# A change to a kernel

A Trainium2 kernel in raw Bass. Each change is traced through the code before it is run; then its result is given, and at the end why.

## The inputs

The reference program's inputs, by name, type and shape:

~~~text
x: float32 [6250, 128]
src: int32 [100000]
dst: int32 [100000]
L0_gnn_W: float32 [128, 128]
L0_gnn_att_src: float32 [8, 16]
L0_gnn_att_dst: float32 [8, 16]
L0_gnn_bias: float32 [128]
L0_gnn_bn_gamma: float32 [128]
L0_gnn_bn_beta: float32 [128]
L1_gnn_W: float32 [128, 128]
L1_gnn_b: float32 [128]
L1_gnn_gamma: float32 [128]
L1_gnn_beta: float32 [128]
L2_gnn_W_pre: float32 [256, 128]
L2_gnn_b_pre: float32 [128]
L2_gnn_W_post: float32 [1664, 128]
L2_gnn_b_post: float32 [128]
L2_gnn_W_lin: float32 [128, 128]
L2_gnn_b_lin: float32 [128]
L2_gnn_gamma: float32 [128]
L2_gnn_beta: float32 [128]
L3_gnn_W_l: float32 [128, 128]
L3_gnn_b_l: float32 [128]
L3_gnn_W_r: float32 [128, 128]
L3_gnn_b_r: float32 [128]
L3_gnn_att: float32 [128]
L3_gnn_bias: float32 [128]
~~~

## The kernel

This version passes the check below. Parts that the changes do not touch are left out, as marked.

~~~python
import concourse.bass as bass
from concourse import mybir
from contextlib import ExitStack
import math
F32, I32, BF16 = mybir.dt.float32, mybir.dt.int32, mybir.dt.bfloat16
ALU, ACT, AX = mybir.AluOpType, mybir.ActivationFunctionType, mybir.AxisListType
P = 128
D = 128
N = 6250
E = 100000
TILES = -(-N // P)
LAST = N - (TILES - 1) * P
CHUNKS = -(-E // P)
# ... lines 14 to 16 left out
GROUPS = -(-(CHUNKS + TILES - 1) // GROUP)
STEPS = GROUPS * GROUP
IT = -(-(STEPS + GROUP) // P)
SPAD = IT * P
SLOTS = GROUP * P
# ... lines 22 to 27 left out
SRC_ROWS = 125
SRC_COLS = E // SRC_ROWS
COUNTED = 16
# ... lines 31 to 33 left out
CH = 4
NCH = -(-TILES // CH)
PNA_PARTS = 13
def whole_program_tensors(nc, ctx):
    g = {}
    def sb(name, shape, dt):
        g[name] = ctx.enter_context(nc.sbuf_tensor(name, shape, dt))
    g["gathered"] = [ctx.enter_context(nc.semaphore(f"gathered{b}")) for b in range(4)]
# ... lines 42 to 54 left out
    sb("end_idx", [P, TILES], I32)
# ... lines 56 to 62 left out
    sb("WF", [P, PNA_PARTS, D], F32)
# ... lines 64 to 89 left out
def wait_alone(eng, sem, value, stood):
    if isinstance(value, int) and value <= 0:
        return
    eng.wait_ge(sem, value)
    if not isinstance(value, int):
        eng.sem_inc(stood, 1)
# ... lines 96 to 131 left out
def build_steps(nc, g, x, src, dst, w):
    with ExitStack() as ctx:
        def sb(name, shape, dt):
            return ctx.enter_context(nc.sbuf_tensor(name, shape, dt))
        sem = Semaphores(nc, ctx, "")
# ... lines 137 to 145 left out
        before = sb("before", [P, IT, SPAD], BF16)
# ... lines 147 to 167 left out
        part = sb("part", [SRC_ROWS, SRC_COLS], I32)
# ... lines 169 to 229 left out
        with nc.Block() as block:
            @block.gpsimd
            def _(pool):
# ... lines 233 to 248 left out
                for k in range(IT):
                    pool.indirect_dma_start(
                        out=edges[:, k, :], out_offset=None, in_=g["step_rows"][:, :],
                        in_offset=bass.IndirectOffsetOnAxis(ap=chunk_i[:, k:k + 1], axis=0)).then_inc(gathered, 16)
# ... lines 253 to 256 left out
            def _(sp):
# ... lines 258 to 263 left out
                sp.dma_start(tail[0:1, 0:TAIL], src[FULL * P:E].unsqueeze(0)).then_inc(tail_in, 16)
                sp.dma_start(tail[0:1, P:P + TAIL], dst[FULL * P:E].unsqueeze(0)).then_inc(tail_in, 16)
# ... lines 266 to 272 left out
                sp.dma_start(last_dst[FULL - whole * P:CHUNKS - whole * P, whole:whole + 1],
                             dst[E - 1:E].unsqueeze(0)).then_inc(last_in, 16)
# ... lines 275 to 282 left out
                sp.dma_start(g["keys"][0:P].unsqueeze(0), padrow[:]).then_inc(keys_out, 16)
                sp.dma_start(g["keys"][P + SPAD * P:2 * P + SPAD * P].unsqueeze(0), padrow[:]).then_inc(keys_out, 16)
# ... lines 285 to 294 left out
            def _(act):
# ... lines 296 to 301 left out
                for k in range(PNA_PARTS):
                    turned_in(k)
                    act.wait_ge(w_product, k + 1)
                    nc.scalar.copy(g["WF"][:, k, :], ps_t[:, 2, 0:D]).then_inc(w_done, 1)
# ... lines 306 to 311 left out
                nc.scalar.activation(g["b3"][:, D:D + 1], ps_t[:, 2, 1:2], ACT.Copy, scale=SLOPE).then_inc(w_done, 1)
# ... lines 313 to 316 left out
            def _(dve):
# ... lines 318 to 326 left out
                def tell_apart():
                    V.tensor_copy(iota_rep[:], ints[0:SRC_ROWS, 0:P].unsqueeze(2).to_broadcast([SRC_ROWS, P, COUNTED])).then_inc(split, 1)
                    dve.wait_ge(raw_in, 16)
                    V.tensor_single_scalar(part[:], raw[:], P - 1, op=ALU.bitwise_and).then_inc(split, 1)
                    dve.wait_ge(split, 2)
                    V.tensor_copy(lo_f[:], part[:]).then_inc(split, 1)
                    dve.wait_ge(split, 3)
                    V.tensor_single_scalar(part[:], raw[:], 7, op=ALU.logical_shift_right).then_inc(split, 1)
                    dve.wait_ge(split, 4)
                    V.tensor_copy(hi_f[:], part[:]).then_inc(split, 1)
                counts_made = [0]
                def onehot(count):
                    for i in range(counts_made[0], counts_made[0] + count):
                        cols = slice(i * COUNTED, (i + 1) * COUNTED)
# ... lines 341 to 401 left out
                V.tensor_tensor(v[:], key[:], key[:, :, 0:1].to_broadcast([P, IT, P]), ALU.is_equal).then_inc(first_step, 1)
                dve.wait_ge(first_step, 3)
                V.tensor_tensor(v[:], v[:], carried_own[:].unsqueeze(2).to_broadcast([P, IT, P]), ALU.mult).then_inc(first_step, 1)
# ... lines 405 to 412 left out
                for k in range(IT):
                    dve.wait_ge(counted, 2 + k)
                    cols = slice(k * P, (k + 1) * P)
# ... lines 416 to 423 left out
            def _(pe):
# ... lines 425 to 467 left out
                nc.tensor.matmul(ps_t[:, 2, 1:2], b_l[:].to_broadcast([D, P]), g["att"][:], start=True, stop=True).then_inc(w_product, 1)
# ... lines 469 to 483 left out
def per_feature(v, tiles=TILES):
    return v.unsqueeze(1).to_broadcast([P, tiles, v.shape[1]])
def norm_matmul(nc, g, name, H, W, NC, evacuate, loads=(), stores=(), column=None):
# ... lines 487 to 489 left out
    with ExitStack() as ctx:
        sem = Semaphores(nc, ctx, name)
# ... lines 492 to 494 left out
        if W is not None:
            HT = ctx.enter_context(nc.sbuf_tensor(name + "_ht", [P, TG, P], F32))
            TP = ctx.enter_context(nc.psum_tensor(name + "_tp", [P, 2, 2, 512], F32))
            OP = ctx.enter_context(nc.psum_tensor(name + "_op", [P, len(banks), 512], F32))
# ... lines 499 to 511 left out
        def tiles(i):
            return slice(i * TG, (i + 1) * TG)
# ... lines 514 to 603 left out
class ResidualNorm:
    def __init__(self, nc, g, ctx, name, norm, ch, products, rows_ring, residual=True):
# ... lines 606 to 608 left out
        def sb(n, shape, dt=F32):
            return ctx.enter_context(nc.sbuf_tensor(name + n, shape, dt))
        self.sem = sem = Semaphores(nc, ctx, name)
# ... lines 612 to 650 left out
    def tiles(self, j):
        return slice(j * self.ch, min((j + 1) * self.ch, TILES))
    def width(self, j):
        return min((j + 1) * self.ch, TILES) - j * self.ch
    def cols(self, j):
        return slice(j * self.ch * P, min((j + 1) * self.ch, TILES) * P)
# ... lines 657 to 665 left out
        V = self.nc.vector
# ... lines 667 to 679 left out
    def apply(self, act, j):
        act.wait_ge(self.col_ready, 1)
        cols = self.UT[:, self.cols(j)]
        self.nc.scalar.activation(cols, cols, ACT.Relu, bias=self.shf[:], scale=self.scl[:]).then_inc(self.applied, 1)
# ... lines 684 to 690 left out
    def add(self, dve, j):
        X = self.g["X"][:, self.tiles(j), :].rearrange("p t d -> p (t d)")
        dve.wait_ge(self.tb_done, j + 1)
        self.nc.vector.tensor_tensor(X, self.TB[:, j % 2, 0:self.width(j) * P], X, ALU.add).then_inc(self.x_in, 1)
    def statistics(self, dve, j):
        V = self.nc.vector
# ... lines 697 to 705 left out
    def row_root(self, pool, j):
# ... lines 707 to 710 left out
        pool.tensor_tensor(rstd, rstd, self.g["mhalf"][:, 0:self.width(j)], ALU.pow).then_inc(self.root, 1)
# ... lines 712 to 725 left out
    def add_rows(self, pool, j):
        X = self.g["X"][:, self.tiles(j), :]
        pool.wait_ge(self.h_done, j + 1)
        pool.tensor_tensor(X, X, self.H[:, j % self.R, 0:self.width(j), :], ALU.add).then_inc(self.xh_done, 1)
# ... lines 730 to 735 left out
    def turned_in(self, act, j, out=None):
# ... lines 737 to 740 left out
        self.nc.scalar.copy(out, self.TP[:, j % 2, 0:self.width(j) * P].rearrange("p (u n) -> p u n", n=P)).then_inc(self.ht_in, 1)
class Count:
    def __init__(self, eng, sem, before):
        self.eng, self.sem, self.n = eng, sem, before
# ... lines 745 to 748 left out
def gather_step(g, pool, table, out, step, gathered):
    pool.indirect_dma_start(out=out, out_offset=None, in_=table,
                            in_offset=bass.IndirectOffsetOnAxis(ap=g["src_idx"][:, step:step + 1], axis=0)).then_inc(gathered, 16)
# ... lines 752 to 754 left out
class SoftmaxParts:
    def __init__(self, nc, g, ctx, name, heads, ACC, scaled, onehot_type=F32):
# ... lines 757 to 759 left out
        def sb(n, shape, dt=F32):
            return ctx.enter_context(nc.sbuf_tensor(name + n, shape, dt))
        self.sem = sem = Semaphores(nc, ctx, name)
        self.LR = sb("LR", [P, 2, SLOTS], BF16)
        self.MS = sb("MS", [heads, 2, SLOTS], BF16)
# ... lines 765 to 785 left out
        self.masks_in = [sem(f"masks_in{b}") for b in range(2)]
        self.start = sem("start")
        self.stood = sem("stood")
# ... lines 789 to 811 left out
    def rows_in(self, sp):
        def locrow(k, c):
            sp.dma_start(self.LR[:, c, :], self.g["row_loc"][bass.ds(k * SLOTS, SLOTS)].partition_broadcast(P)).then_inc(self.locrow_in[c], 16)
        def body(k, i, b):
# ... lines 816 to 820 left out
            for t, row in ((self.MS, "row_start"), (self.ME, "row_end")):
                sp.dma_start(t[:, c, :], self.g[row][bass.ds(k * SLOTS, SLOTS)].partition_broadcast(self.heads)).then_inc(self.masks_in[c], 16)
        in_groups_of_four(sp, body)
    def prepare(self, dve):
        V = self.nc.vector
# ... lines 826 to 832 left out
        V, c = self.nc.vector, b % 2
# ... lines 834 to 837 left out
    def node_slots(self, act, k, i, b, read):
# ... lines 839 to 842 left out
        self.nc.scalar.activation(self.SQ[:], self.LR[:, c, :], ACT.Square, bias=self.g["iota_col"][:], scale=-1.0).then_inc(self.sq_done, 1)
        wait_alone(act, self.sq_done, k + 1, self.stood)
        wait_alone(act, read, k - 1, self.stood)
        self.nc.scalar.activation(self.ST[:, c, :], self.SQ[:], ACT.Relu, bias=self.g["ones"][:, 0:1], scale=-1.0).then_inc(self.st_done, 1)
    def running_maxima(self, dve, k, i, b):
        V, p = self.nc.vector, b % 2
        last, CM, drop = self.last, self.CM, self.drop
        dve.wait_ge(self.masks_in[p], 32 * (2 * i + b // 2 + 1))
        dve.wait_ge(self.scores_done, k + 1)
        V.tensor_tensor_scan(out=self.ET[:], data0=self.MS[:, p, :], data1=self.ET[:],
                             initial=last[:, 1 - p:2 - p], op0=ALU.add, op1=ALU.max).then_inc(self.maxima_step, 1)
        dve.wait_ge(self.lf_done, k + 1)
        V.tensor_scalar(self.OH[:], self.g["iota_row"][0:self.heads, :], self.LF[:, p:p + 1], None, ALU.is_equal)
        V.tensor_scalar(self.cont[:], self.MS[:, p, 0:1], -0.5, None, ALU.is_ge).then_inc(self.maxima_step, 1)
        dve.wait_ge(self.maxima_step, 3 * k + 2)
        V.tensor_tensor_scan(out=CM[:, ::-1], data0=self.ME[:, p, ::-1], data1=self.ET[:, ::-1],
                             initial=-BIG, op0=ALU.add, op1=ALU.max).then_inc(self.cm_step, 1)
        V.tensor_copy(last[:, p:p + 1], self.ET[:, SLOTS - 1:SLOTS]).then_inc(self.cm_done, 1)
# ... lines 861 to 864 left out
    def edge_nodes(self, k, b):
        self.nc.scalar.copy(self.LOC[:, b, :], self.g["loc"][:, bass.ds(k * GROUP, GROUP)]).then_inc(self.loc_in, 1)
# ... lines 867 to 877 left out
        V, h = self.nc.vector, self.heads
# ... lines 879 to 886 left out
    def accumulate(self, dve, k, tiles, between=()):
# ... lines 888 to 893 left out
        V, ACC, R, h = self.nc.vector, self.ACC, self.R, self.heads
# ... lines 895 to 897 left out
        for cols in self.scaled:
# ... lines 899 to 915 left out
    def close(self, dve):
        dve.wait_ge(self.acc_done, self.changes * GROUPS + 1)
# ... lines 918 to 921 left out
def gat_pass(nc, g, table, destination, ACC):
    heads, hd, AC = HEADS, HF, ACC.shape[2]
    WC = D + heads
    with ExitStack() as ctx:
        def sb(n, shape, dt=F32):
            return ctx.enter_context(nc.sbuf_tensor("e0_" + n, shape, dt))
        parts = SoftmaxParts(nc, g, ctx, "e0_", heads, ACC, (slice(0, D), slice(D, WC)), BF16)
        sem = parts.sem
        G = sb("G", [P, 4, GROUP, WC])
        S = sb("S", [P, 2, GROUP, P])
# ... lines 932 to 954 left out
        with nc.Block() as block:
# ... lines 956 to 962 left out
            def _(act):
# ... lines 964 to 968 left out
                def onehots(k, b):
# ... lines 970 to 978 left out
                    nc.scalar.activation(S[:, b % 2], APART[:], ACT.Relu, bias=g["ones"][:, 0:1], scale=-1.0).then_inc(s_done, 1)
# ... lines 980 to 991 left out
            def _(dve):
# ... lines 993 to 1015 left out
                def score_sums(k, i, b, part):
# ... lines 1017 to 1019 left out
                    else:
                        dve.wait_ge(summed, 3 * k + part)
# ... lines 1022 to 1098 left out
def gatv2_pass(nc, g, table, minus_xr, ACC, att):
    AC = D + 1
    HALF = GROUP // 2
    with ExitStack() as ctx:
        def sb(n, shape, dt=F32):
            return ctx.enter_context(nc.sbuf_tensor("v_" + n, shape, dt))
        sem = Semaphores(nc, ctx, "v_")
# ... lines 1106 to 1110 left out
        MS = sb("MS", [GROUP, 2, P], BF16)
# ... lines 1112 to 1115 left out
        S = sb("S", [P, 2, GROUP, P])
        RH = sb("RH", [P, GROUP, AC])
        PW = sb("PW", [P, 2 * GROUP])
        cols = sb("cols", [P, GROUP])
# ... lines 1120 to 1126 left out
        own = sb("own", [GROUP, P])
# ... lines 1128 to 1140 left out
        last_row, before = ROWS[0:1, 160:160 + GROUP], ROWS[0:GROUP, 192:193]
# ... lines 1142 to 1144 left out
        masks_in = [sem(f"masks_in{c}") for c in range(2)]
# ... lines 1146 to 1148 left out
        stood = sem("stood")
# ... lines 1150 to 1180 left out
        with nc.Block() as block:
# ... lines 1182 to 1190 left out
            def _(sp):
# ... lines 1192 to 1195 left out
                def body(k, i, b):
                    c = b % 2
                    wait(sp, st_done, k - 1)
                    sp.dma_start(LR[:, c, :], g["row_loc"][bass.ds(k * SLOTS, SLOTS)].partition_broadcast(P)).then_inc(locrow_in[c], 16)
                    wait(sp, drop_done, k - 1)
                    for t, row in ((MS, "row_start"), (ME, "row_end"), (MF, "row_first")):
                        sp.dma_start(t[:, c, :], g[row][bass.ds(k * SLOTS, SLOTS)].rearrange("(s e) -> s e", e=P)).then_inc(masks_in[c], 16)
                in_groups_of_four(sp, body)
            @block.scalar
            def _(act):
# ... lines 1206 to 1210 left out
                def node_slots(k, i, b):
# ... lines 1212 to 1215 left out
                    nc.scalar.activation(SQ[:], LR[:, c, :], ACT.Square, bias=g["iota_col"][:], scale=-1.0).then_inc(sq_done, 1)
                    wait_alone(act, sq_done, k + 1, stood)
                    wait_alone(act, nx_done, 2 * (k - 1), stood)
                    nc.scalar.activation(ST[:, c, :], SQ[:], ACT.Relu, bias=g["ones"][:, 0:1], scale=-1.0).then_inc(st_done, 1)
# ... lines 1220 to 1228 left out
                def weighted_rows(k, b):
# ... lines 1230 to 1233 left out
                    for s in range(GROUP):
                        wait_alone(act, mm_done, GROUP * (k - 1) + s + 1, stood)
                        nc.scalar.activation(RH[:, s, :], G[:, b, s, 0:AC], ACT.Copy, scale=PW[:, s:s + 1]).then_inc(rh_done, 1)
# ... lines 1237 to 1252 left out
            def _(dve):
# ... lines 1254 to 1273 left out
                def maxima_in_steps(k, i, b):
                    c = b % 2
                    dve.wait_ge(masks_in[c], 48 * (2 * i + b // 2 + 1))
# ... lines 1277 to 1285 left out
                def over_steps(k, i, b):
# ... lines 1287 to 1293 left out
                    V.tensor_tensor_scan(out=state[:, lo + 1:lo + 1 + GROUP], data0=whole[:, bass.ds(k * GROUP, GROUP)], data1=last_row,
                                         initial=state[:, lo:lo + 1], op0=ALU.add, op1=ALU.max).then_inc(state_done, 1)
                def maxima(k, b):
# ... lines 1297 to 1299 left out
                    V.scalar_tensor_tensor(CM[:], MF[:, c, :], before, own[:], ALU.add, ALU.max).then_inc(cm_done, 1)
# ... lines 1301 to 1303 left out
                def columns_out(k, b):
                    dve.wait_ge(columns_done, k + 1)
                    V.tensor_tensor(cols[:], columns, G[:, b, :, D + 1], ALU.add).then_inc(cols_in, 1)
                def factors_of_nodes(k, b):
                    dve.wait_ge(pw_done, k + 1)
                    V.tensor_tensor(R[:, b % 2, :], PW[:, GROUP:2 * GROUP], others[:, bass.ds(k * GROUP, GROUP)], ALU.max).then_inc(r_done, 1)
                def tiles_of(k):
                    return load_tiles(nc, mybir.EngineType.DVE, g["tile_row"], k * GROUP, GROUP)
                def add(k, b, tiles, steps):
                    if steps[0] == 0:
                        dve.wait_ge(r_done, k + 1)
                    for s in steps:
                        dst = ACC[:, bass.ds(tiles[s], 1), :].rearrange("p o c -> p (o c)")
# ... lines 1317 to 1345 left out
                add(GROUPS - 1, GROUPS - 1, tiles_of(GROUPS - 1), range(GROUP))
                dve.wait_ge(acc_done, PARTS + 1 + GROUP * GROUPS)
            @block.tensor
            def _(pe):
                def tiles_of(k):
                    return load_tiles(nc, mybir.EngineType.PE, g["tile_row"], k * GROUP, GROUP)
                def destinations(k, b, tiles, h):
# ... lines 1353 to 1356 left out
                    for s in range(HALF):
                        step = h * HALF + s
                        for part in range(3):
                            ins = nc.tensor.matmul(NX[:, s * P:(s + 1) * P],
                                                   XR[:, bass.ds(tiles[step], 1), part, :].rearrange("p o d -> p (o d)"),
                                                   ST[:, b % 2, step * P:(step + 1) * P], start=(part == 0), stop=(part == 2))
# ... lines 1363 to 1376 left out
                def step_scores(k):
                    wait_alone(pe, cols_in, k + 1, stood)
                    nc.tensor.transpose(scores, cols[:], g["eye"][:]).then_inc(sc_done, 1)
# ... lines 1380 to 1385 left out
                def turn_weights(k):
# ... lines 1387 to 1389 left out
                    nc.tensor.matmul(factors, fac[:].to_broadcast([GROUP, P]), g["eye"][0:GROUP, 0:GROUP], start=True, stop=True)
# ... lines 1391 to 1410 left out
                def body(k, i, b):
# ... lines 1412 to 1424 left out
                    if not (isinstance(k, int) and k >= GROUPS - 2):
# ... lines 1426 to 1430 left out
                    if not (isinstance(k, int) and k >= GROUPS - 2):
                        destinations(k + 2, b, tiles, 0)
                in_groups_of_four(pe, body)
                sums(GROUPS - 1, GROUPS - 1, range(GROUP))
        sem.clear()
        for b in range(4):
            g["rows_gathered"][b] += 16 * GROUP * (GROUPS // 4)
def sum_pass(nc, g, table, ACC):
# ... lines 1439 to 1441 left out
    with ExitStack() as ctx:
        sem = Semaphores(nc, ctx, name)
        G = ctx.enter_context(nc.sbuf_tensor(name + "G", [P, 2, GROUP, AC], F32))
        S = ctx.enter_context(nc.sbuf_tensor(name + "S", [P, 2, GROUP, P], F32))
        steps = ctx.enter_context(nc.sbuf_tensor(name + "steps", [P, SPAD], I32))
        ends = ctx.enter_context(nc.sbuf_tensor(name + "ends", [P, SPAD, 2], F32))
# ... lines 1448 to 1451 left out
        stood = sem("p_stood")
# ... lines 1453 to 1460 left out
        with nc.Block() as block:
            @block.gpsimd
            def _(pool):
                for k in range(GROUPS):
# ... lines 1465 to 1470 left out
            def _(act):
                act.wait_ge(ends_made, 2)
                def body(k, i, b):
                    wait_alone(act, mm_done, k - 1, stood)
                    nc.scalar.copy(G[:, b, :, D + 1:AC], ends[:, bass.ds(k * GROUP, GROUP), :]).then_inc(ends_in, 1)
                in_groups_of_two(act, body)
            @block.vector
            def _(dve):
                V = nc.vector
                def add(k, b):
                    tiles = load_tiles(nc, mybir.EngineType.DVE, g["tile_row"], k * GROUP, GROUP)
                    dve.wait_ge(mm_done, k + 1)
                    for s, t in enumerate(tiles):
                        dst = ACC[:, bass.ds(t, 1), :].rearrange("p o c -> p (o c)")
# ... lines 1485 to 1490 left out
                V.tensor_scalar(ends[:, :, 1], g["loc_end"][:], 0.0, g["iota_col"][:], ALU.is_ge, ALU.mult).then_inc(ends_made, 1)
                dve.wait_ge(numbered, 1)
                V.scalar_tensor_tensor(ends[:, :, 0], g["loc_end"][:], 0.0, steps[:], ALU.is_ge, ALU.mult).then_inc(ends_made, 1)
                dve.wait_ge(nodes_in, 1)
                def body(k, i, b):
                    wait(dve, mm_done, k - 1)
                    V.tensor_tensor(S[:, b], *onehot_rows(NODES, g["loc"], k), ALU.is_equal).then_inc(s_done, 1)
                    if not (isinstance(k, int) and k == 0):
                        add(k - 1, 1 - b)
                in_groups_of_two(dve, body)
                add(GROUPS - 1, 1)
                dve.wait_ge(acc_done, GROUP * GROUPS + 1)
            @block.tensor
            def _(pe):
                pe.wait_ge(start, 1)
                def body(k, i, b):
                    wait(pe, acc_done, 1 + GROUP * (k - 1) if not isinstance(k, int) or k >= 2 else 0)
# ... lines 1508 to 1516 left out
        for b in range(2):
            g["rows_gathered"][b] += 16 * GROUP * (GROUPS // 2)
def moments_pass(nc, g, table, extremes, ACC):
# ... lines 1520 to 1522 left out
    with ExitStack() as ctx:
        def sb(n, shape, dt=F32):
            return ctx.enter_context(nc.sbuf_tensor(name + n, shape, dt))
        sem = Semaphores(nc, ctx, name)
# ... lines 1527 to 1533 stand in the diff
        zero = sb("zero", [P, 2 * D])
        GT = ctx.enter_context(nc.psum_tensor(name + "GT", [P, SLOTS], F32))
        BK = ctx.enter_context(nc.psum_tensor(name + "BK", [P, 2, 512], F32))
        OUT = ctx.enter_context(nc.psum_tensor(name + "OUT", [P, 3, 512], F32))
# ... lines 1538 to 1544 stand in the diff
        start = sem("start")
        gt_done = sem("gt_done")
        mn_done = sem("mn_done")
        scanned = sem("scanned")
# ... lines 1549 to 1554 left out
        with nc.Block() as block:
            @block.gpsimd
            def _(pool):
                for k in range(GROUPS):
                    wait(pool, pair_done, (k - Q + 1) * PAIRS)
                    for s in range(GROUP):
                        gather_step(g, pool, table[:, :], G[:, k % Q, s, :], k * GROUP + s, gathered[k % Q])
            @block.sync
# ... lines 1563 to 1577 stand in the diff
                sp.wait_ge(zero_stored, 16)
                for c in range(2):
                    for q in range(PAIRS):
                        sp.wait_ge(stored[c][q], 16 * (GROUPS // 2))
# ... lines 1582 to 1590 stand in the diff
                    nc.scalar.activation(SQ[:, b % 2], G[:, b], ACT.Square).then_inc(sq_done, 1)
                def back(k, i, b):
                    for q in range(PAIRS):
                        wait_alone(act, bk_done, PAIRS * k + q + 1, stood)
                        if not (isinstance(k, int) and k < 2):
                            wait_alone(act, stored[b % 2][q], 16 * (2 * i + b // 2), stood)
                        nc.scalar.copy(XB[:, b % 2, q], BK[:, q % 2, :].rearrange("p (s c) -> p s c", s=2)).then_inc(xb_done, 1)
                def body(k, i, b):
                    squares(k, i, b)
                    back(k, i, b)
                    if not (isinstance(k, int) and k >= GROUPS - 2):
# ... lines 1602 to 1606 left out
            def _(dve):
# ... lines 1608 to 1610 left out
                def add(k, tiles, pairs):
                    for q in pairs:
                        dve.wait_ge(pair_done, PAIRS * k + q + 1)
                        for s in (2 * q, 2 * q + 1):
                            dst = ACC[:, bass.ds(tiles[s], 1), :].rearrange("p o c -> p (o c)")
                            dve.wait_ge(acc_done, k * GROUP + s + 1)
                            V.tensor_tensor(dst, dst, OUT[:, q % 3, (s % 2) * 2 * D:(s % 2 + 1) * 2 * D], ALU.add).then_inc(acc_done, 1)
                V.memset(XT[:, 1, 0, SLOTS - 1:SLOTS], BIG).then_inc(start, 1)
                V.memset(XT[:, 1, 1, SLOTS - 1:SLOTS], -BIG).then_inc(start, 1)
                V.tensor_copy(NODES[:], g["iota_row"][:]).then_inc(start, 1)
                V.memset(zero[:], 0.0).then_inc(start, 1)
                V.memset(ACC[:], 0.0).then_inc(acc_done, 1)
                dve.wait_ge(start, 4)
                def body(k, i, b):
# ... lines 1625 to 1635 stand in the diff
                    if not is_first(k):
                        add(k - 1, tiles, (0,))
                    wait(dve, pair_done, PAIRS * (k - 1))
                    V.tensor_tensor(S[:, c], *onehot_rows(NODES, g["loc"], k), ALU.is_equal).then_inc(s_done, 1)
# ... lines 1640 to 1642 left out
                add(GROUPS - 1, tiles_of(GROUPS - 1), range(PAIRS))
                dve.wait_ge(acc_done, GROUP * GROUPS + 1)
            @block.tensor
            def _(pe):
                def turn(k, i, b):
                    wait(pe, scanned, 2 * k)
# ... lines 1649 to 1652 left out
                def turn_back(k, c, q):
                    pe.wait_ge(scanned, 2 * k + 2)
# ... lines 1655 to 1688 left out
                sums(GROUPS - 1, Q - 1, range(PAIRS))
        sem.clear()
        for b in range(Q):
            g["rows_gathered"][b] += 16 * GROUP * (GROUPS // Q)
def gat_to_gcn(nc, g, ACC, XPA, H0):
    with ExitStack() as ctx:
        def sb(n, shape):
            return ctx.enter_context(nc.sbuf_tensor("f0_" + n, shape, F32))
        st = ResidualNorm(nc, g, ctx, "r0_", 0, CH, False, 4)
        sem = st.sem
# ... lines 1699 to 1709 left out
        with nc.Block() as block:
# ... lines 1711 to 1741 left out
            def _(pe):
                for j in range(st.n):
                    wait(pe, st.ut_in, j - 1)
                    pe.wait_ge(own_scaled, j + 1)
                    for u in range(st.width(j)):
# ... lines 1747 to 1754 left out
            def _(dve):
# ... lines 1756 to 1760 left out
                c.then(V.tensor_tensor(r[:], big, none[:].unsqueeze(2).to_broadcast(th), ALU.add))
# ... lines 1762 to 1773 left out
                def by_head(rows, weight, j, done):
                    heads = rows[:, st.tiles(j), 0:D].rearrange("p t (h f) -> p t h f", h=HEADS)
                    V.tensor_tensor(heads, heads, weight[:, st.tiles(j), :].unsqueeze(3).to_broadcast([P, st.width(j), HEADS, HF]),
# ... lines 1777 to 1785 left out
                for j in range(st.n + 3):
# ... lines 1787 to 1792 left out
                    if i >= 0:
                        dve.wait_ge(st.h_done, i + 1)
                        V.tensor_tensor(T[:, st.tiles(i), :], st.H[:, i % st.R, 0:st.width(i), :],
                                        g["rs_out"][:, st.tiles(i)].unsqueeze(2).to_broadcast([P, st.width(i), D]),
                                        ALU.mult).then_inc(st.taken, 1)
        sem.clear()
def gcn_to_pna(nc, g, ACC):
    with ExitStack() as ctx:
        def sb(n, shape, dt=F32):
            return ctx.enter_context(nc.sbuf_tensor("f1_" + n, shape, dt))
        st = ResidualNorm(nc, g, ctx, "r1_", 1, CH, True, 4)
        sem = st.sem
# ... lines 1805 to 1810 left out
        OP = ctx.enter_context(nc.psum_tensor("f1_OP", [P, 2, 2, 512], F32))
# ... lines 1812 to 1819 left out
        with nc.Block() as block:
            @block.gpsimd
            def _(pool):
                pool.wait_ge(counted, 2)
                for j in range(st.n):
                    rs = rs_in[:, st.tiles(j)]
                    pool.tensor_tensor(rs, rs, g["mhalf"][:, 0:st.width(j)], ALU.pow).then_inc(rs_root, 1)
# ... lines 1827 to 1833 left out
            def _(sp):
                tab2, own = (g[n].rearrange("(t p) d -> p t d", p=P) for n in ("tab2", "own2"))
                for j in range(st.n):
                    tl = st.tiles(j)
                    sp.wait_ge(st.ht_in, j + 1)
                    sp.dma_start(g["ht2"][:, st.cols(j)], HTF[:, tl, :].rearrange("p t n -> p (t n)")).then_inc(stored, 16)
                    sp.wait_ge(b_in, j + 1)
                    sp.dma_start(tab2[:, tl, :], B[:, tl, :]).then_inc(stored, 16)
                    sp.wait_ge(st.taken, j + 1)
                    sp.dma_start(own[:, tl, :], PD[:, tl, :]).then_inc(stored, 16)
                sp.wait_ge(stored, 16 * 3 * st.n)
            @block.scalar
            def _(act):
                for j in range(st.n + 1):
                    if j < st.n:
                        act.wait_ge(a_turned, j + 1)
                        wait(act, st.ut_turned, j - 1)
                        nc.scalar.copy(AT[:, j % 2, 0:st.width(j) * P], st.TP[:, j % 2, 0:st.width(j) * P]).then_inc(at_in, 1)
                    if j >= 1:
                        st.columns_in(act, j - 1, g["b1"][:])
                for j in range(st.n + 4):
# ... lines 1855 to 1861 left out
                    if i >= 0:
                        act.wait_ge(st.product, i + 1)
                        nc.scalar.copy(B[:, st.tiles(i), :], OP[:, i % 2, 0, 0:st.width(i) * D].rearrange("p (u d) -> p u d", d=D)).then_inc(b_in, 1)
            @block.tensor
            def _(pe):
                for j in range(st.n + 1):
                    if j < st.n:
                        pe.wait_ge(rows_scaled, j + 1)
                        wait(pe, at_in, j - 1)
                        for u in range(st.width(j)):
# ... lines 1872 to 1874 left out
                    if i >= 0:
                        pe.wait_ge(at_in, i + 1)
                        wait(pe, st.ut_in, i - 1)
                        nc.tensor.matmul(st.TB[:, i % 2, 0:st.width(i) * P], g["W1"][:], AT[:, i % 2, 0:st.width(i) * P],
                                         start=True, stop=True).then_inc(st.ut_turned, 1)
                for j in range(st.n + 3):
# ... lines 1881 to 1885 left out
                    if i >= 0:
# ... lines 1887 to 1889 left out
                        for half in range(2):
                            for u in range(st.width(i)):
                                ins = nc.tensor.matmul(OP[:, i % 2, half, u * D:(u + 1) * D], HTF[:, i * CH + u, :],
# ... lines 1893 to 1895 left out
            def _(dve):
# ... lines 1897 to 1901 left out
                V.tensor_copy(g["end_idx"][:], end_f[:]).then_inc(indexed, 1)
                for j in range(st.n + 3):
                    if j < st.n:
                        rows = ACC[:, st.tiles(j), 0:D]
                        dve.wait_ge(rs_root, j + 1)
                        V.tensor_tensor(rows, rows, rs_in[:, st.tiles(j)].unsqueeze(2).to_broadcast([P, st.width(j), D]),
# ... lines 1908 to 1911 left out
                for j in range(st.n + 4):
# ... lines 1913 to 1918 left out
                    if i >= 0:
                        dve.wait_ge(st.product, i + 1)
                        V.tensor_tensor(PD[:, st.tiles(i), :], OP[:, i % 2, 1, 0:st.width(i) * D].rearrange("p (u d) -> p u d", d=D),
                                        per_feature(g["b_pre"][:], st.width(i)), ALU.add).then_inc(st.taken, 1)
# ... lines 1923 to 1928 stand in the diff
        def sb(n, shape, dt=F32):
            return ctx.enter_context(nc.sbuf_tensor("f2_" + n, shape, dt))
# ... lines 1931 to 1939 stand in the diff
        U = sb("U", [P, URING, D])
        s1 = sb("s1", [P, TILES])
        s2 = sb("s2", [P, TILES])
        has = sb("has", [P, TILES])
        rd = sb("rd", [P, TILES])
# ... lines 1945 to 1953 stand in the diff
        squared = sem("squared")
        varied = sem("varied")
        clipped = sem("clipped")
        rooted = sem("rooted")
        lh_added = sem("lh_added")
        added = sem("added")
        p_turned = sem("p_turned")
        hp_in = sem("hp_in")
        p_product = sem("p_product")
# ... lines 1963 to 1966 left out
        stored = sem("stored")
        upto = [min((j + 1) * CP, TILES) for j in range(st.n)]
        with nc.Block() as block:
# ... lines 1970 to 1981 stand in the diff
            @block.sync
            def _(sp):
# ... lines 1984 to 1995 stand in the diff
                    sp.dma_start(rows[:, st.tiles(j), :], T[:, st.tiles(j), :]).then_inc(stored, 16)
                sp.wait_ge(stored, 16 * st.n)
            @block.scalar
            def _(act):
                def square(j):
                    act.wait_ge(meaned, j + 1)
                    wait(act, varied, j - 1)
                    nc.scalar.activation(M2[:, j % 2, 0:st.width(j), :], mean[:, st.tiles(j), :], ACT.Square).then_inc(squared, 1)
                def root(j):
                    act.wait_ge(clipped, j + 1)
                    nc.scalar.activation(sq[:, st.tiles(j), :], sq[:, st.tiles(j), :], ACT.Sqrt).then_inc(rooted, 1)
                def parts_in(t):
                    act.wait_ge(p_turned, t + 1)
                    wait(act, p_product, t - 1)
                    nc.scalar.copy(HP[:, t % 2], st.TP[:, t % 2, :].rearrange("p (a n) -> p a n", a=4)).then_inc(hp_in, 1)
                def first_term(t):
                    act.wait_ge(p_product, t + 1)
                    wait(act, u_done, t - 1)
                    nc.scalar.copy(T0[:, t % 2], OP[:, t % 2, 0:D]).then_inc(t0_in, 1)
                def columns_in(j):
                    act.wait_ge(u_turned, upto[j])
                    nc.scalar.activation(st.UT[:, st.cols(j)], st.TB[:, j % 2, 0:st.width(j) * P], ACT.Identity,
# ... lines 2018 to 2023 left out
                for t in range(TILES):
                    j = t // CP
# ... lines 2026 to 2028 left out
                    if t % CP == 0 and j + 2 < st.n:
                        square(j + 2)
                    if t % CP == 1 and j >= 2:
                        columns_in(j - 2)
                    if t % CP == 2 and j + 2 < st.n:
                        root(j + 2)
                first_term(TILES - 1)
                for j in range((TILES - 2) // CP - 1, st.n):
# ... lines 2037 to 2045 left out
            def _(pe):
                def turn(t):
                    j, u = t // CP, t % CP
                    if u == 0:
                        pe.wait_ge(rooted, j + 1)
# ... lines 2051 to 2057 stand in the diff
                    j, u = t // CP, t % CP
# ... lines 2059 to 2069 stand in the diff
                    pe.wait_ge(u_done, t + 1)
                    if u == 0:
                        wait(pe, st.ut_in, j - 1)
                    nc.tensor.transpose(st.TB[:, j % 2, u * P:(u + 1) * P], U[:, t % URING], g["eye"][:]).then_inc(u_turned, 1)
# ... lines 2074 to 2080 left out
                for j in range(st.n + 3):
# ... lines 2082 to 2086 left out
                    if i >= 0:
                        pe.wait_ge(st.ht_in, i + 1)
                        wait(pe, st.taken, i - 1)
                        for u in range(st.width(i)):
                            nc.tensor.matmul(OP[:, 2 * (i % 2), u * (D + 1):(u + 1) * (D + 1)], st.HT[:, i % 2, u, :],
                                             g["W3"][:, 0:D + 1], start=True, stop=True)
                            ins = nc.tensor.matmul(OP[:, 2 * (i % 2) + 1, u * D:(u + 1) * D], st.HT[:, i % 2, u, :],
# ... lines 2094 to 2096 left out
            def _(dve):
                V = nc.vector
                def by_tile(v, j):
                    return v[:, st.tiles(j)].unsqueeze(2).to_broadcast([P, st.width(j), D])
                def moments(j):
# ... lines 2102 to 2122 stand in the diff
                    wait(dve, u_turned, t - URING + 1)
                    dve.wait_ge(second, t + 1)
                    V.scalar_tensor_tensor(U[:, t % URING], OP[:, t % 2, 2 * D:3 * D], s2[:, t:t + 1], T0[:, t % 2],
                                           ALU.mult, ALU.add).then_inc(u_done, 1)
# ... lines 2127 to 2129 left out
                dve.wait_ge(logs, 1)
                c.then(V.reciprocal(rd[:], rd[:]))
                c.then(V.tensor_scalar(s1[:], s2[:], 1.0 / AVG_LOG, None, ALU.mult))
                c.then(V.reciprocal(s2[:], s1[:]))
# ... lines 2134 to 2139 stand in the diff
                        moments(j + 2)
                    if t >= 1:
# ... lines 2142 to 2147 stand in the diff
                for j in range((TILES - 3) // CP - 1, st.n):
                    st.column_stats(dve, j)
                st.column_scale(dve)
                for j in range(st.n + 4):
# ... lines 2152 to 2157 left out
                    if i >= 0:
                        w = st.width(i)
                        dve.wait_ge(st.product, i + 1)
                        V.tensor_tensor(T[:, st.tiles(i), :], OP[:, 2 * (i % 2), 0:w * (D + 1)].rearrange("p (u d) -> p u d", d=D + 1),
                                        per_feature(g["b3"][:, 0:D + 1], w), ALU.add)
                        V.scalar_tensor_tensor(XR[:, st.tiles(i), :], OP[:, 2 * (i % 2) + 1, 0:w * D].rearrange("p (u d) -> p u d", d=D), -1.0,
# ... lines 2164 to 2180 left out
def layer_pna(nc, g, XR):
    with ExitStack() as ctx:
        ACC = ctx.enter_context(nc.sbuf_tensor("ACC2", [P, TILES, 2 * D], F32))
        moments_pass(nc, g, g["tab2"], g["ends2"], ACC)
        pna_to_gatv2(nc, g, ACC, XR)
def layer_gatv2(nc, g, XR, out):
    with ExitStack() as ctx:
        sem = Semaphores(nc, ctx, "z_")
# ... lines 2189 to 2195 left out
        with nc.Block() as block:
            @block.vector
            def _(dve):
# ... lines 2199 to 2203 left out
                for j in range(NCH):
                    tl = slice(j * CH, min((j + 1) * CH, TILES))
                    for t in range(tl.start, tl.stop):
# ... lines 2207 to 2209 left out
                    V.scalar_tensor_tensor(g["X"][:, tl, :], ACC[:, tl, 1:D + 1], 0.0, g["X"][:, tl, :], ALU.max, ALU.add).then_inc(out_rows, 1)
# ... lines 2211 to 2220 left out
def gnn_kernel(nc, w, out):
    with ExitStack() as ctx:
# ... lines 2223 to 2226 left out
        with nc.sbuf_tensor("XR3n", [P, TILES, D], F32) as XR:
# ... lines 2228 to 2247 left out
~~~

## The check

Each version is built for the chip and then run in the instruction-level simulator with its race detector on. The run must end, and the outputs must be finite and agree with the reference within bounds. A version can fail by a data race, a semaphore race, a deadlock, NaN or inf, wrong values, a read of memory that it has not written, or a refusal by the build. The simulator fills memory that was never written with NaN and refuses most reads of bytes that still belong to an earlier tile.

## Change 1, to the kernel above

~~~diff
--- before.py
+++ after.py
@@ -1527,7 +1527,7 @@
         G = sb("G", [P, Q, GROUP, D])
         SQ = sb("SQ", [P, 2, GROUP, D])
         S = sb("S", [P, 2, GROUP, P])
-        MS = sb("MS", [P, 2, SLOTS], BF16)
+        MS = sb("MS", [P, 4, SLOTS], BF16)
         MN = sb("MN", [P, 2, SLOTS], BF16)
         XT = sb("XT", [P, 2, 2, SLOTS])
         XB = sb("XB", [P, 2, PAIRS, 2, 2 * D])
@@ -1538,7 +1538,7 @@
         NODES = ctx.enter_context(nc.psum_tensor(name + "NODES", [P, P], F32))
         gathered = g["gathered"]
         base = g["rows_gathered"][:]
-        masks_in = [sem(f"masks_in{b}") for b in range(2)]
+        masks_in = [sem(f"masks_in{b}") for b in range(4)]
         stored = [[sem(f"stored{c}{q}") for q in range(PAIRS)] for c in range(2)]
         zero_stored = sem("zero_stored")
         stood = sem("p_stood")
@@ -1563,15 +1563,16 @@
             def _(sp):
                 rows = extremes.rearrange("(s p) c -> p s c", p=P)
                 def masks(k, b):
-                    sp.dma_start(MS[:, b % 2, :], g["row_start"][bass.ds(k * SLOTS, SLOTS)].partition_broadcast(P)).then_inc(masks_in[b % 2], 16)
+                    sp.dma_start(MS[:, b, :], g["row_start"][bass.ds(k * SLOTS, SLOTS)].partition_broadcast(P)).then_inc(masks_in[b], 16)
                 def body(k, i, b):
+                    if not (isinstance(k, int) and k >= GROUPS - 4):
+                        sp.wait_ge(scanned, 2 * k + 2)
+                        masks(k + 4, b)
                     for q in range(PAIRS):
                         sp.wait_ge(xb_done, PAIRS * k + q + 1)
                         sp.dma_start(rows[:, bass.ds(k * GROUP + 2 * q + 1, 2), :], XB[:, b % 2, q]).then_inc(stored[b % 2][q], 16)
-                        if q == 0 and not (isinstance(k, int) and k >= GROUPS - 2):
-                            masks(k + 2, b)
-                masks(0, 0)
-                masks(1, 1)
+                for b in range(4):
+                    masks(b, b)
                 sp.wait_ge(start, 4)
                 sp.dma_start(rows[:, 0, :], zero[:]).then_inc(zero_stored, 16)
                 in_groups_of_four(sp, body)
@@ -1582,9 +1583,9 @@
             @block.scalar
             def _(act):
                 def minus_masks(k, i, b):
-                    wait_alone(act, masks_in[b % 2], 16 * (2 * i + b // 2 + 1), stood)
+                    wait_alone(act, masks_in[b], 16 * (i + 1), stood)
                     wait_alone(act, scanned, 2 * k - 3, stood)
-                    nc.scalar.activation(MN[:, b % 2], MS[:, b % 2, :], ACT.Copy, scale=-1.0).then_inc(mn_done, 1)
+                    nc.scalar.activation(MN[:, b % 2], MS[:, b, :], ACT.Copy, scale=-1.0).then_inc(mn_done, 1)
                 def squares(k, i, b):
                     wait_alone(act, gathered[b], base[b] + 16 * GROUP * (i + 1), stood)
                     wait_alone(act, pair_done, PAIRS * (k - 1), stood)
@@ -1625,11 +1626,11 @@
                     c = b % 2
                     if not is_first(k):
                         tiles = tiles_of(k - 1)
-                    dve.wait_ge(masks_in[c], 16 * (2 * i + b // 2 + 1))
+                    dve.wait_ge(masks_in[b], 16 * (i + 1))
                     dve.wait_ge(gt_done, k + 1)
                     dve.wait_ge(mn_done, k + 1)
                     wait(dve, bk_done, PAIRS * (k - 1))
-                    for m, (mask, op) in enumerate(((MN[:, c], ALU.min), (MS[:, c, :], ALU.max))):
+                    for m, (mask, op) in enumerate(((MN[:, c], ALU.min), (MS[:, b, :], ALU.max))):
                         wait(dve, scanned, 2 * k)
                         V.tensor_tensor_scan(out=XT[:, c, m, :], data0=mask, data1=GT[:],
                                              initial=XT[:, 1 - c, m, SLOTS - 1:SLOTS], op0=ALU.add, op1=op).then_inc(scanned, 1)
@@ -1923,6 +1924,7 @@
         sem.clear()
 def pna_to_gatv2(nc, g, ACC, XR):
     CP = 3
+    RING = 5
     PARTS = 13
     URING = 3
     with ExitStack() as ctx:
@@ -1931,9 +1933,9 @@
         st = ResidualNorm(nc, g, ctx, "r2_", 2, CP, True, 3, residual=False)
         sem = st.sem
         mean, sq, T = ACC[:, :, 0:D], ACC[:, :, D:2 * D], ACC[:, :, 0:D + 1]
-        OWN = sb("OWN", [P, 3, CP, D])
-        HR = sb("HR", [P, 3, CP * P])
-        LH = sb("LH", [P, 2, CP, 2, D])
+        OWN = sb("OWN", [P, RING, CP, D])
+        HR = sb("HR", [P, RING, CP * P])
+        LH = sb("LH", [P, RING, CP, 2, D])
         M2 = sb("M2", [P, 2, CP, D])
         HP = sb("HP", [P, 2, 4, P])
         T0 = sb("T0", [P, 2, D])
@@ -1945,9 +1947,9 @@
         OP = ctx.enter_context(nc.psum_tensor("f2_OP", [P, 4, 512], F32))
         chain = sem("chain")
         logs = sem("logs")
-        own_in = [sem(f"own_in{b}") for b in range(3)]
-        hr_in = [sem(f"hr_in{b}") for b in range(3)]
-        lh_in = [sem(f"lh_in{b}") for b in range(2)]
+        own_in = [sem(f"own_in{b}") for b in range(RING)]
+        hr_in = [sem(f"hr_in{b}") for b in range(RING)]
+        lh_in = [sem(f"lh_in{b}") for b in range(RING)]
         meaned = sem("meaned")
         scaled = sem("scaled2")
         owned = sem("owned")
@@ -1970,12 +1972,12 @@
             @block.gpsimd
             def _(pool):
                 for j in range(st.n):
-                    if j >= 2:
-                        pool.wait_ge(p_turned, upto[j - 2])
+                    if j >= RING:
+                        pool.wait_ge(p_turned, upto[j - RING])
                     for u in range(st.width(j)):
                         t = j * CP + u
-                        pool.indirect_dma_start(out=LH[:, j % 2, u].rearrange("p m d -> p (m d)"), out_offset=None, in_=g["ends2"][:, :],
-                                                in_offset=bass.IndirectOffsetOnAxis(ap=g["end_idx"][:, t:t + 1], axis=0)).then_inc(lh_in[j % 2], 16)
+                        pool.indirect_dma_start(out=LH[:, j % RING, u].rearrange("p m d -> p (m d)"), out_offset=None, in_=g["ends2"][:, :],
+                                                in_offset=bass.IndirectOffsetOnAxis(ap=g["end_idx"][:, t:t + 1], axis=0)).then_inc(lh_in[j % RING], 16)
                 st.column_root(pool)
                 for j in range(st.n):
                     st.row_root(pool, j)
@@ -1984,12 +1986,12 @@
                 own = g["own2"].rearrange("(t p) d -> p t d", p=P)
                 for j in range(st.n):
                     w = st.width(j)
-                    if j >= 3:
-                        sp.wait_ge(added, j - 2)
-                        sp.wait_ge(lh_added, j - 2)
-                        sp.wait_ge(p_product, upto[j - 3])
-                    sp.dma_start(OWN[:, j % 3, 0:w, :], own[:, st.tiles(j), :]).then_inc(own_in[j % 3], 16)
-                    sp.dma_start(HR[:, j % 3, 0:w * P], g["ht2"][:, st.cols(j)]).then_inc(hr_in[j % 3], 16)
+                    if j >= RING:
+                        sp.wait_ge(added, j - RING + 1)
+                        sp.wait_ge(lh_added, j - RING + 1)
+                        sp.wait_ge(p_product, upto[j - RING])
+                    sp.dma_start(OWN[:, j % RING, 0:w, :], own[:, st.tiles(j), :]).then_inc(own_in[j % RING], 16)
+                    sp.dma_start(HR[:, j % RING, 0:w * P], g["ht2"][:, st.cols(j)]).then_inc(hr_in[j % RING], 16)
                 rows = g["tab3"].rearrange("(t p) d -> p t d", p=P)
                 for j in range(st.n):
                     sp.wait_ge(st.taken, j + 1)
@@ -2051,7 +2053,7 @@
                         pe.wait_ge(lh_added, j + 1)
                         pe.wait_ge(added, j + 1)
                     wait(pe, hp_in, t - 1)
-                    for a, part in enumerate((mean[:, t, :], LH[:, j % 2, u, 0, :], LH[:, j % 2, u, 1, :], sq[:, t, :])):
+                    for a, part in enumerate((mean[:, t, :], LH[:, j % RING, u, 0, :], LH[:, j % RING, u, 1, :], sq[:, t, :])):
                         ins = nc.tensor.transpose(st.TP[:, t % 2, a * P:(a + 1) * P], part, g["eye"][:])
                     ins.then_inc(p_turned, 1)
                 def multiply(t):
@@ -2059,11 +2061,11 @@
                     pe.wait_ge(hp_in, t + 1)
                     wait(pe, u_done, t - 1)
                     if u == 0:
-                        pe.wait_ge(hr_in[j % 3], 16 * (j // 3 + 1))
+                        pe.wait_ge(hr_in[j % RING], 16 * (j // RING + 1))
                     for a in range(4):
                         nc.tensor.matmul(OP[:, t % 2, 0:3 * D].rearrange("p (r d) -> p r d", r=3), HP[:, t % 2, a, :],
                                          g["WF"][:, 1 + a:PARTS:4, :], start=(a == 0), stop=False)
-                    nc.tensor.matmul(OP[:, t % 2, 0:D], HR[:, j % 3, u * P:(u + 1) * P], g["WF"][:, 0, :],
+                    nc.tensor.matmul(OP[:, t % 2, 0:D], HR[:, j % RING, u * P:(u + 1) * P], g["WF"][:, 0, :],
                                      start=False, stop=True).then_inc(p_product, 1)
                 def turn_out(t):
                     j, u = t // CP, t % CP
@@ -2102,21 +2104,23 @@
                     tl, w = st.tiles(j), st.width(j)
                     V.tensor_tensor(mean[:, tl, :], mean[:, tl, :], by_tile(rd, j), ALU.mult).then_inc(meaned, 1)
                     V.tensor_tensor(sq[:, tl, :], sq[:, tl, :], by_tile(rd, j), ALU.mult).then_inc(scaled, 1)
-                    own = OWN[:, j % 3, 0:w, :]
-                    dve.wait_ge(own_in[j % 3], 16 * (j // 3 + 1))
+                    own = OWN[:, j % RING, 0:w, :]
+                    dve.wait_ge(own_in[j % RING], 16 * (j // RING + 1))
                     V.tensor_tensor(own, own, by_tile(has, j), ALU.mult).then_inc(owned, 1)
-                    ends = LH[:, j % 2, 0:w]
-                    dve.wait_ge(lh_in[j % 2], 16 * sum(st.width(i) for i in range(j % 2, j + 1, 2)))
-                    dve.wait_ge(owned, j + 1)
-                    V.tensor_tensor(ends, ends, own.unsqueeze(2).to_broadcast([P, w, 2, D]), ALU.add).then_inc(lh_added, 1)
                 def deviations(j):
                     tl, w = st.tiles(j), st.width(j)
                     dve.wait_ge(squared, j + 1)
                     dve.wait_ge(scaled, j + 1)
                     V.tensor_tensor(sq[:, tl, :], sq[:, tl, :], M2[:, j % 2, 0:w, :], ALU.subtract).then_inc(varied, 1)
-                    V.tensor_tensor(mean[:, tl, :], mean[:, tl, :], OWN[:, j % 3, 0:w, :], ALU.add).then_inc(added, 1)
+                    V.tensor_tensor(mean[:, tl, :], mean[:, tl, :], OWN[:, j % RING, 0:w, :], ALU.add).then_inc(added, 1)
                     dve.wait_ge(varied, j + 1)
                     V.tensor_scalar(sq[:, tl, :], sq[:, tl, :], 0.0, STD_EPS, ALU.max, ALU.add).then_inc(clipped, 1)
+                def ends_of_runs(j):
+                    w = st.width(j)
+                    ends = LH[:, j % RING, 0:w]
+                    dve.wait_ge(lh_in[j % RING], 16 * sum(st.width(i) for i in range(j % RING, j + 1, RING)))
+                    dve.wait_ge(owned, j + 1)
+                    V.tensor_tensor(ends, ends, OWN[:, j % RING, 0:w, :].unsqueeze(2).to_broadcast([P, w, 2, D]), ALU.add).then_inc(lh_added, 1)
                 def other_terms(t):
                     dve.wait_ge(t0_in, t + 1)
                     V.scalar_tensor_tensor(T0[:, t % 2], OP[:, t % 2, D:2 * D], s1[:, t:t + 1], T0[:, t % 2], ALU.mult, ALU.add).then_inc(second, 1)
@@ -2134,6 +2138,7 @@
                 for j in range(2):
                     moments(j)
                     deviations(j)
+                    ends_of_runs(j)
                 for t in range(TILES):
                     j = t // CP
                     if t % CP == 0 and j + 2 < st.n:
@@ -2142,6 +2147,7 @@
                         other_terms(t - 1)
                     if t % CP == 1 and j + 2 < st.n:
                         deviations(j + 2)
+                        ends_of_runs(j + 2)
                     if t % CP == 2 and j >= 2:
                         st.column_stats(dve, j - 2)
                 other_terms(TILES - 1)
~~~

### Trace

1. The hunks, in order.
   - `MS` goes from 2 to 4 slots of SLOTS bf16.
   - `masks_in` goes from 2 to 4 semaphores.
   - SP: `masks(k + 4, b)` moves to the head of `body`, behind `sp.wait_ge(scanned, 2 * k + 2)`. Four masks are primed instead of two.
   - ACT `minus_masks` and the DVE scans use slot `b` and count `16 * (i + 1)`.
   - `pna_to_gatv2`: `RING = 5`. `OWN` and `HR` go from 3 to 5 slots, `LH` from 2 to 5, with their semaphores.
   - Pool and SP back-pressure waits use `RING`; PE reads of `LH` and `HR` use `% RING`.
   - DVE: the tail of `moments` (wait on `lh_in`, wait on `owned`, add into `LH`) leaves and becomes `ends_of_runs`, called after `deviations` in the prologue and in the main loop.

2. The mask ring. Does a refill overwrite a slot still being read? Slot b of trip k is read by ACT (`MS[:, b, :]` into `MN`, raising `mn_done`) and by the second scan of trip k. DVE passes `dve.wait_ge(mn_done, k + 1)` before its scans, and the second scan raises `scanned` to 2k+2. For k=0 SP waits for 2, then writes slot 0 for trip 4. Both readers of slot 0 are done. For k=5 the wait is 12 and slot 1 receives trip 9. Closed by `sp.wait_ge(scanned, 2 * k + 2)`.

3. The mask counts. Trip k = 4i+b, as `gathered[b]` with `16 * GROUP * (i + 1)` also uses it. Slot 0 receives trips 0, 4, 8, so its semaphore reads 16, 32, 48 against waits of 16(i+1). Each slot has only one DMA in flight, because the refill follows `scanned`, which follows the ACT and DVE waits on the previous value. No foreign increment can satisfy a wait.

4. The last masks. Trip GROUPS-5 loads GROUPS-1, and later trips skip when k is a Python int. `in_groups_of_four` is left out; a guard of four fits one peeled group of four, and no printed line contradicts that. Could SP stall before storing `XB`? `scanned` 2k+2 needs masks, `gt_done`, `mn_done` and `bk_done` of trip k-2. PE's turn-back of trip k itself waits for `scanned` 2k+2, so SP's new wait asks for nothing later than `xb_done` of that trip already implies.

5. Space. `MS` grows by two slots; the three rings grow by 2·1536 + 2·1536 + 3·3072 = 15360 bytes per partition. The full total cannot be formed, since many global tensors are left out. Nine more semaphores are taken in all, two in one pass and seven in the other; nothing printed shows them running out.

6. `LH` on Pool. For j=5 the wait is `p_turned >= upto[0]` = 3, so all the transposes of the three tiles reading `LH` slot 0 are done. For j=16 (the last, 49 = 16·3+1, width 1) the wait is `upto[11]` = 36, the tiles of group 11, which shared slot 1. The `lh_in` wait sums widths over i ≡ j mod 5: for j=5 that is 16·6 = 96, the full total of both groups. Increments beyond it cannot start before `p_turned`. Sound.

7. `OWN` and `HR` on SP. For j=5: `added >= 1`, `lh_added >= 1`, `p_product >= 3`. These cover the two DVE readers of `OWN[:, 0]` and the PE reader of `HR[:, 0]`. `own_in` and `hr_in` are waited at 16·(j//5+1), one DMA per slot and trip. Closed by those three waits.

8. The DVE block that moved. Which waits went with it? The old `moments` held `dve.wait_ge(lh_in[j % 2], ...)` and `dve.wait_ge(owned, j + 1)`. Both now stand in `ends_of_runs`, which is called after `deviations`. Who else depended on `owned`? `deviations` executes `V.tensor_tensor(mean[:, tl, :], mean[:, tl, :], OWN[:, j % RING, 0:w, :], ALU.add)`, reading the bytes that `V.tensor_tensor(own, own, by_tile(has, j), ALU.mult).then_inc(owned, 1)` writes.

9. Does another wait cover that read? The prologue for j=0 on DVE runs: mean·rd (`meaned`=1); sq·rd (`scaled`=1); wait `own_in[0]` 16; OWN·has (`owned`=1); wait `squared` 1; wait `scaled` 1; subtract (`varied`); add reading OWN[0]; wait `varied` 1; clip; then, in `ends_of_runs`, wait `lh_in` and wait `owned` 1. `scaled` is raised by the instruction before the OWN write, so it says nothing of that write. `squared` comes from ACT after `meaned`, earlier still. The first wait on `owned` follows the read.

10. Does issue order on DVE order the pair? The Trainium skill's VectorE page states that the drain between DVE operations does not make a same-engine read-after-write safe. One instruction, the subtract, stands between write and read, and the page reports that one intervening DVE operation removed the stale read in measurement. That is an observation of timing, not a synchronisation. This code orders exactly such a pair elsewhere: the clip reads `sq` written by the subtract, with the `added` instruction between, and still has `dve.wait_ge(varied, j + 1)`. For the OWN pair no semaphore edge exists, so a detector that goes by semaphores sees it unordered.

11. The main loop. `moments(2)` comes at t=0; at t=1 `other_terms(0)` waits `second` 1, raised by a later DVE instruction, before `deviations(2)`. That may cover j=2 onward. The prologue for j=0 and j=1 has no such wait between. `ends_of_runs` itself is covered by its own waits, and PE still waits `lh_added` and `added`.

12. Deadlock in the new order? `ends_of_runs(j+2)` runs at t=3j+1. `lh_in` for group j+2 needs `p_turned` up to group j-3 only, and PE needs `lh_added` j+3 only for tile 3(j+2). No cycle shows.

13. Weighing. Rings, counts and back-pressure close. The read of `OWN` in `deviations(0)` after its in-place scaling has lost its only wait, on every schedule. The forecast is a data race on `OWN`, reported by the race detector before any value comparison; correct values by timing would not clear it.

Verdict before the run: it fails with a data race (chance of passing: 7 in 100).

### Result

The version failed with a data race.

~~~text
RaceCondition: Single-core race (core 0)
READ(f2_OWN) without proper synchronization with prior op WRITE(f2_OWN) which is DVE instruction #5916, but this READ is only synchronized with DVE instructions through #5915.
Prior Instruction I-20830 : DVE TensorTensor wait:S[r2_own_in0]>=16 out=[dt.float32@f2_OWN_set:[[1920, 128], [1, 384]]] in=[dt.float32@f2_OWN_set:[[1920, 128], [1, 384]], dt.float32@f2_has_set:[[49, 128], [1, 3], [0, 128]]] op=AluOpType.mult  update:S[r2_owned]++1
Current Instruction I-20834 : DVE TensorTensor out=[dt.float32@ACC2_set:[[12544, 128], [256, 3], [1, 128]]] in=[dt.float32@ACC2_set:[[12544, 128], [256, 3], [1, 128]], dt.float32@f2_OWN_set:[[1920, 128], [1, 384]]] op=AluOpType.add  update:S[r2_added]++1
~~~

## Trying a fix

Steps 8 to 10 found it: write #5916 is the `OWN` scaling that raises `r2_owned`; the read raising `r2_added` is `deviations`, synchronized only through #5915, the `sq` scaling behind `scaled`. The moved `owned` wait must stand before that read; `ends_of_runs` always follows, so one wait serves both.

~~~diff
--- before.py
+++ after.py
@@ -2113,4 +2113,5 @@
                     dve.wait_ge(scaled, j + 1)
                     V.tensor_tensor(sq[:, tl, :], sq[:, tl, :], M2[:, j % 2, 0:w, :], ALU.subtract).then_inc(varied, 1)
+                    dve.wait_ge(owned, j + 1)
                     V.tensor_tensor(mean[:, tl, :], mean[:, tl, :], OWN[:, j % RING, 0:w, :], ALU.add).then_inc(added, 1)
                     dve.wait_ge(varied, j + 1)
@@ -2120,5 +2121,4 @@
                     ends = LH[:, j % RING, 0:w]
                     dve.wait_ge(lh_in[j % RING], 16 * sum(st.width(i) for i in range(j % RING, j + 1, RING)))
-                    dve.wait_ge(owned, j + 1)
                     V.tensor_tensor(ends, ends, OWN[:, j % RING, 0:w, :].unsqueeze(2).to_broadcast([P, w, 2, D]), ALU.add).then_inc(lh_added, 1)
                 def other_terms(t):
~~~

The wait for `owned` at j + 1 now stands between the scaling and its first reader, and every `ends_of_runs(j)` follows `deviations(j)` on DVE, so its read stays covered. `moments(j)` raises `owned` earlier on the same engine, so no deadlock arises. No space or semaphore is added. What remains is a second fault behind the first, in left-out lines or in the deeper rings; the trace closes the printed ones. Chance of passing: 88 in 100.

The patched version passed the check.

The pass confirms that a wait on `owned` before the first read of `OWN` cures the reported race, and that the rings, counts and space hold in the simulator; the patched version was not run on a chip. The wait holds back only the add into `mean` and what follows it on DVE; the subtract still goes ahead of it. The deeper rings and the later `ends_of_runs` stay. The end of `moments`, where the wait stood before, would also do, ahead of the subtract.

## Why change 1 failed

The rule is the message's: a read needs a wait or an explicit drain that reaches the write it depends on, even within one engine, and the code keeps it for `varied`. Before the change the wait on `owned` at the end of `moments` protected `deviations` as well.

For a chip, the Trainium skill's VectorE page says the drain makes no same-engine read-after-write safe, but also that one intervening operation removed the stale read in its measurement, and the subtract stands between here. Whether a chip would read stale data was not run.

The trace in hindsight. Steps 8 to 10 decided it, and step 13's forecast of `OWN` came true.

Step 4 rested on the left-out `in_groups_of_four`, and step 11 left j=2 onward as a guess. The patched version waits on `owned` for every j, so that guess no longer matters. Its pass settles in the simulator the doubts on the rings, space and deadlock.

To carry over. When a block that holds a wait is moved later on the same engine, list every instruction it used to precede and check that each reader of the awaited write still has, ahead of it, a wait or an explicit drain that reaches that write, even on one VectorE queue. It may be a wait on the write's own semaphore or, for a write by a compute engine such as VectorE, on one that a later compute instruction of that engine raises.
